# A change to a kernel

A Trainium2 kernel in raw Bass. Each change is traced through the code before it is run; then its result is given, and at the end why.

## The inputs

The reference program's inputs, by name, type and shape:

~~~text
L0_attn_x: float32 [4, 2048, 512]
L0_attn_W_kv_down: float32 [512, 128]
L0_attn_W_k_up: float32 [128, 512]
L0_attn_W_v_up: float32 [128, 512]
L0_attn_W_q: float32 [512, 512]
L0_attn_W_q_rope: float32 [512, 32]
L0_attn_W_k_rope: float32 [128, 32]
L0_attn_W_o: float32 [512, 512]
L0_ffn_W_r: float32 [512, 512]
L0_ffn_W_k: float32 [512, 512]
L0_ffn_W_v: float32 [512, 512]
L0_ffn_mu_r: float32 [512]
L0_ffn_mu_k: float32 [512]
L0_c: float32 [4, 512]
L0_wmod: float32 [512, 3072]
~~~

## The kernel

This version passes the check below. Parts that the changes do not touch are left out, as marked.

~~~python
from contextlib import ExitStack
import concourse.bass as bass
from concourse import mybir
F32 = mybir.dt.float32
F32R = mybir.dt.float32r
BF16 = mybir.dt.bfloat16
ALU = mybir.AluOpType
ACT = mybir.ActivationFunctionType
AX_X = mybir.AxisListType.X
P = 128
NB, T, D = 4, 2048, 512
NH, HD, DR = 16, 32, 32
DC = 128
CH = 512
NCH = NB * T // CH
TCH = T // CH
NC = D // P
TB = CH // P
GH = P // HD
NG = NH // GH
NU = NG * NB
SCALE = (HD + DR) ** -0.5
EPS = 1e-5
MASKED = -1e30
def as_f32(ap):
    return ap.bitcast(F32)
def waits(eng, *pairs):
    pairs = [(sem, v if isinstance(v, int) else eng.snap(v)) for sem, v in pairs]
    for sem, v in pairs:
        eng.wait_ge(sem, v)
def wait_alone(eng, sem, value, mark):
    eng.wait_ge(sem, value)
    eng.sem_inc(mark, 1)
def three_pass(mm, out, stat, mov, first=True, last=True):
    mm(out, stat[0], mov[0], start=first, stop=False)
    mm(out, stat[1], mov[0], start=False, stop=False)
    return mm(out, stat[0], mov[1], start=False, stop=last)
def setup(nc, keep, dram, scratch):
    with ExitStack() as ctx:
        sb = lambda n, s, d: ctx.enter_context(nc.sbuf_tensor("mod_" + n, s, d))
        sem = lambda n: ctx.enter_context(nc.semaphore("mod_" + n))
# ... lines 42 to 46 left out
        ps_col = ctx.enter_context(nc.psum_tensor("mod_ps_col", [P, 6 * NC, NB], F32))
        ps_row = ctx.enter_context(nc.psum_tensor("mod_ps_row", [NB, 2, D], F32))
# ... lines 49 to 80 left out
        def _(dve):
# ... lines 82 to 92 left out
            link(dve.tensor_scalar(e_t[:], e_t[:], 1.0, None, ALU.add))
            link(dve.reciprocal(e_t[:], e_t[:]))
            dve.tensor_tensor(s_t[:], c_t[:], e_t[:], ALU.mult).then_inc(s_ready, 1)
            dve.wait_ge(col_ready, 1)
            for part, (idx, plus) in enumerate(((0, 0.0), (1, 1.0), (3, 0.0), (4, 1.0))):
                for b in range(NB):
                    dve.tensor_scalar(keep["mod"][:, part, :, b * TCH:(b + 1) * TCH],
                                      ps_col[:, idx * NC:(idx + 1) * NC, b:b + 1].broadcast_to([P, NC, TCH]),
                                      plus, None, ALU.add)
# ... lines 102 to 105 left out
            link(dve.tensor_scalar(graw[:], graw[:], -1.0, None, ALU.add))
# ... lines 107 to 109 left out
        def _(pe):
            pe.wait_ge(w_in, 16)
            pe.wait_ge(s_ready, 1)
            for i in range(6 * NC):
                for c in range(NC):
                    mm = pe.matmul(ps_col[:, i, :], wmod[:, c, i * P:(i + 1) * P], s_t[:, c, :],
                                   start=(c == 0), stop=(c == NC - 1))
            mm.then_inc(col_ready, 1)
            for j, part in enumerate((2, 5)):
                for c in range(NC):
                    mm = pe.matmul(ps_row[:, j, :], s_t[:, c, :], wmod[:, c, part * D:(part + 1) * D],
                                   start=(c == 0), stop=(c == NC - 1))
            mm.then_inc(row_ready, 1)
def projection(nc, keep, dram, scratch):
    with ExitStack() as ctx:
        sb = lambda n, s, d: ctx.enter_context(nc.sbuf_tensor("prj_" + n, s, d))
        sem = lambda n: ctx.enter_context(nc.semaphore("prj_" + n))
# ... lines 127 to 149 left out
        ps_t = ctx.enter_context(nc.psum_tensor("prj_ps_t", [P, NC, CH], F32))
        ps = ctx.enter_context(nc.psum_tensor("prj_ps_proj", [P, 4, CH], F32))
# ... lines 152 to 162 left out
        IDX = {g: i for i, g in enumerate(GRP)}
        USES = [len(range(s, NGRP, 4)) for s in range(4)]
        HI = {g: i + 1 for i, g in enumerate(["c", "q0", "q1", "q2", "q3", "k0", "k1", "k2", "k3"])}
# ... lines 166 to 177 left out
        def _(sp):
# ... lines 179 to 194 left out
            to = {a: scratch[a].rearrange("(g n) p t -> n p g t", g=NG) for a in ("q_hi", "q_lo", "k_hi", "k_lo")}
            to_v = scratch["v"].rearrange("(g n) p m c -> n p g m c", g=NG)
            to_r = [[scratch[a].rearrange("(g n) p t -> n p g t", g=NG) for a in pr]
                    for pr in (("qr_hi", "kr_hi"), ("qr_lo", "kr_lo"))]
            def body(n, load_x, load_tab):
# ... lines 200 to 203 left out
                sp.dma_start(to["q_hi"][n], as_f32(q[0][:])).then_inc(st_q, 16)
# ... lines 205 to 208 left out
                sp.dma_start(to["q_lo"][n], as_f32(q[1][:])).then_inc(st_q, 16)
# ... lines 210 to 212 left out
                for j in range(2):
                    sp.dma_start(to_r[0][j][n], as_f32(rot[0][:, j, None, :]).broadcast_to([DR, NG, CH])).then_inc(st_r, 16)
                wait_alone(sp, rot_lo, 2 * n + 2, sp_mark)
                for j in range(2):
                    sp.dma_start(to_r[1][j][n], as_f32(rot[1][:, j, None, :]).broadcast_to([DR, NG, CH])).then_inc(st_r, 16)
                wait_alone(sp, hi_ready, len(HI) * n + HI["k3"], sp_mark)
                sp.dma_start(to["k_hi"][n], as_f32(k[0][:])).then_inc(st_k, 16)
                for g in ("k3", "k2", "k1", "k0"):
                    wait_alone(sp, *was_taken(g, n), sp_mark)
                sp.dma_start(to["k_lo"][n], as_f32(k[1][:])).then_inc(st_k, 16)
# ... lines 223 to 232 left out
        def _(dve):
            for t in taken:
                dve.sem_inc(t, 1)
            dve.wait_ge(w_in, 16 * 10)
            for i, (raw, (hi, lo)) in enumerate(weights):
                dve.wait_ge(w_hi, i + 1)
                dve.tensor_tensor(lo[:], raw[:], as_f32(hi[:]), ALU.subtract).then_inc(w_lo, 1)
            def layernorm(n):
# ... lines 241 to 247 left out
                dve.tensor_scalar(veps[:], mv[:, :, 1], EPS, None, ALU.add).then_inc(veps_done, 1)
            def normalise(n, reuse):
                dve.wait_ge(rstd_done, n + 1)
                if reuse:
                    dve.wait_ge(t_ready, NC * n)
                for m in range(TB):
                    dve.tensor_scalar(xn[:, m, :], x_sb[:, m, :], mv[:, m, 0:1], rstd[:, m:m + 1],
                                      ALU.subtract, ALU.mult).then_inc(xn_ready, 1)
            def modulate(n, reuse):
                for c in range(NC):
# ... lines 258 to 260 left out
                    dve.tensor_scalar(h_f[:, c, :], ps_t[:, c, :], keep["mod"][:, 1, c, bass.ds(n, 1)],
                                      keep["mod"][:, 0, c, bass.ds(n, 1)], ALU.mult, ALU.add).then_inc(hf_ready, 1)
            def rotate(g, j, n, reuse):
# ... lines 264 to 273 left out
                dve.tensor_tensor(rot_f[:, j, :], rot_a[:, j, :], rot_b[:, j, :], ALU.add).then_inc(rot_sum, 1)
            def low_part(g, dst, hi, n, store, per):
# ... lines 276 to 279 left out
                dve.tensor_tensor(dst, ps[:, b, :], as_f32(hi), ALU.subtract).then_inc(taken[b], 1)
            def body(n, nxt, reuse):
                rotate("qr", 0, n, reuse)
                low_part("c", ckv[1][:], ckv[0][:], n, None, 0)
                if nxt:
                    layernorm(n + 1)
                low_part("q0", q[1][:, 0, :], q[0][:, 0, :], n, st_q, 32)
                if nxt:
                    normalise(n + 1, True)
                for g in range(1, 3):
                    low_part(f"q{g}", q[1][:, g, :], q[0][:, g, :], n, st_q, 32)
                if nxt:
# ... lines 292 to 297 left out
            normalise(0, False)
# ... lines 299 to 304 left out
        def _(act):
            for s in (st_q, st_k, st_v, st_r):
                act.sem_inc(s, 1)
# ... lines 308 to 325 left out
            def body(n, nxt):
# ... lines 327 to 330 left out
                if nxt:
# ... lines 332 to 345 left out
        def _(pool):
            def inv_std(n):
                pool.wait_ge(veps_done, n + 1)
                pool.tensor_tensor(rstd[:], veps[:], keep["minus_half"][:], ALU.pow).then_inc(rstd_done, 1)
            def low_h(n):
                for c in range(NC):
                    pool.wait_ge(hhi_ready, NC * n + c + 1)
                    pool.tensor_tensor(h[1][:, c, :], h_f[:, c, :], as_f32(h[0][:, c, :]), ALU.subtract).then_inc(hlo_ready, 1)
            def low_rotary(j, n):
                pool.wait_ge(rot_hi, 2 * n + j + 1)
                pool.tensor_tensor(rot[1][:, j, :], rot_f[:, j, :], as_f32(rot[0][:, j, :]), ALU.subtract).then_inc(rot_lo, 1)
            def body(n, nxt):
                low_rotary(0, n)
                if nxt:
                    inv_std(n + 1)
                    low_h(n + 1)
                low_rotary(1, n)
            inv_std(0)
            low_h(0)
            with pool.Fori(0, NCH - 1) as n:
                body(n, True)
            body(NCH - 1, False)
        @block.tensor
        def _(pe):
            mm = pe.matmul
            def transposes(n, reuse):
                pe.wait_ge(xn_ready, TB * n + TB)
                if reuse:
                    pe.wait_ge(hf_ready, NC * n)
                for c in range(NC):
                    for m in range(TB):
                        last = pe.transpose(ps_t[:, c, m * P:(m + 1) * P], xn[:, m, c * P:(c + 1) * P], keep["ident_f"][:])
                    last.then_inc(t_ready, 1)
            def over_channels(g, w, lo_col, width, n):
                pe.wait_ge(*bank_free(g, n))
                for c in range(NC):
                    last = three_pass(mm, ps[0:width, IDX[g] % 4, :],
                                      [a[:, c, lo_col:lo_col + width] for a in w], [a[:, c, :] for a in h],
                                      first=(c == 0), last=(c == NC - 1))
                last.then_inc(grp_ready, 1)
            def from_latent(g, stat, mov, width, n):
                pe.wait_ge(*bank_free(g, n))
                three_pass(mm, ps[0:width, IDX[g] % 4, :], stat, mov).then_inc(grp_ready, 1)
            def body(n, nxt):
                pe.wait_ge(hlo_ready, NC * n + NC)
                over_channels("qr", w_qr, 0, 2 * DR, n)
                over_channels("c", w_down, 0, DC, n)
                for g in range(3):
                    over_channels(f"q{g}", w_q, g * P, P, n)
                if nxt:
                    transposes(n + 1, True)
                over_channels("q3", w_q, 3 * P, P, n)
                pe.wait_ge(*was_taken("c", n))
                from_latent("kr", [a[:] for a in w_kr], [a[:] for a in ckv], 2 * DR, n)
                for g in range(NG):
                    from_latent(f"k{g}", [a[:, 0, g * P:(g + 1) * P] for a in w_up], [a[:] for a in ckv], P, n)
                for m in range(TB):
                    from_latent(f"v{m}", [a[:, m * P:(m + 1) * P] for a in ckv], [a[:, 1, :] for a in w_up], P, n)
            pe.wait_ge(w_lo, len(weights))
            transposes(0, False)
            with pe.Fori(0, NCH - 1) as n:
                body(n, True)
            body(NCH - 1, False)
STEPS = [TB * (j + 1) for j in range(TCH)]
FIRST = [sum(STEPS[:j]) for j in range(TCH)]
NSTEP = sum(STEPS)
# ... lines 412 to 440 stand in the diff
        sb = lambda n, s, d: ctx.enter_context(nc.sbuf_tensor("att_" + n, s, d))
        sem = lambda n: ctx.enter_context(nc.semaphore("att_" + n))
        k_a = sb("k_a", [P, GH, T], F32R)
        k_b = sb("k_b", [2 * HD + 1, GH, T], F32R)
        q_a = [sb(f"q_a{j}", [P, GH, CH], F32R) for j in range(TCH)]
# ... lines 446 to 452 stand in the diff
        o_raw, rden, o_sb = (sb(n, [P, CH], F32) for n in ("o_raw", "rden", "o_sb"))
        ps_s = [ctx.enter_context(nc.psum_tensor(f"att_ps_s{i}", [P, CH], F32)) for i in range(SBANKS)]
        ps_o = ctx.enter_context(nc.psum_tensor("att_ps_o", [P, CH], F32))
        ps_d = ctx.enter_context(nc.psum_tensor("att_ps_d", [P, CH], F32))
        ps_m = ctx.enter_context(nc.psum_tensor("att_ps_m", [P, MBANKS, CH], F32))
        q_in = [sem(f"q_in{j}") for j in range(TCH)]
        k_in = [sem(f"k_in{j}") for j in range(TCH)]
        v_in = [sem(f"v_in{j}") for j in range(TCH)]
        m_in = [sem(f"m_in{j}") for j in range(TCH)]
# ... lines 462 to 472 stand in the diff
        max_ready = sem("max_ready")
# ... lines 474 to 492 stand in the diff
                return pv_done, NSTEP * u + FIRST[j] + STEPS[j] + RING
            return den_ready, len(CLOSED) * u + CLOSED.index(j) + 2
# ... lines 495 to 501 stand in the diff
            return NPIECE * (u - 1 if j < 2 else u) + NAHEAD + ORDER.index((j, "turn")) + 1
        sp_mark, dve_mark, pool_mark = sem("sp_mark"), sem("dve_mark"), sem("pool_mark")
        block = ctx.enter_context(nc.Block())
        @block.sync
        def _(sp):
            heads = {a: scratch[a].rearrange("n (h r) t -> n r h t", h=GH) for a in ("q_hi", "q_lo", "k_hi", "k_lo")}
            def rotary(a, i):
                return scratch[a][i][:, None, :].broadcast_to([DR, GH, CH])
            def load_q(u, j):
                i = TCH * u + j
                for row, src in ((0, heads["q_hi"][i]), (HD, rotary("qr_hi", i)),
                                 (2 * HD, heads["q_hi"][i]), (3 * HD, rotary("qr_hi", i))):
                    sp.dma_start(as_f32(q_a[j][row:row + HD, :, :]), src).then_inc(q_in[j], 16)
                for row, src in ((0, heads["q_lo"][i]), (HD, rotary("qr_lo", i))):
                    sp.dma_start(as_f32(q_b[j][row:row + HD, :, :]), src).then_inc(q_in[j], 16)
            def load_k(u, j):
                i = TCH * u + j
                for row, src in ((0, heads["k_hi"][i]), (HD, rotary("kr_hi", i)),
                                 (2 * HD, heads["k_lo"][i]), (3 * HD, rotary("kr_lo", i))):
# ... lines 521 to 526 stand in the diff
                wait_alone(sp, piece_taken, turned(u, j), sp_mark)
                sp.dma_start(as_f32(q_b[j][2 * HD:2 * HD + 1, :, :]).rearrange("o h (r t) -> o (h r) t", t=P),
                             as_f32(neg_max[:, j, :])).then_inc(m_in[j], 16)
            def store_o(u, j):
# ... lines 531 to 536 stand in the diff
                    if nxt:
                        wait_alone(sp, scores_ready, GH * (NSTEP * u + FIRST[j] + STEPS[j]), sp_mark)
                        load_q(u + 1, j)
                    store_o(u, j)
                if nxt:
                    for j in range(TCH):
                        wait_alone(sp, scores_ready, GH * (NSTEP * u + FIRST[TCH - 1] + TB * (j + 1)), sp_mark)
                        load_k(u + 1, j)
                        wait_alone(sp, pv_done, NSTEP * u + FIRST[TCH - 1] + TB * (j + 1) + RING, sp_mark)
                        load_v(u + 1, j)
                        if j == 1:
                            place_max(u + 1, 0)
                    load_q(u + 1, TCH - 1)
# ... lines 550 to 558 stand in the diff
            with sp.Fori(0, NU - 1) as u:
                body(u, True)
            body(NU - 1, False)
            sp.wait_ge(o_stored, 16 * NU * TCH + 1)
        @block.scalar
        def _(act):
            act.sem_inc(probs_ready, SBANKS)
            act.sem_inc(o_copied, 1)
            def exponentials(u, j, i):
                s = FIRST[j] + i
                c0 = max(0, i - TB * j) * P
                old = (s - RING) % NSTEP
                for hh in range(GH):
                    act.wait_ge(scores_ready, GH * (NSTEP * u + s) + hh + 1)
# ... lines 573 to 579 stand in the diff
            def take_output(u, j):
                act.wait_ge(pv_done, NSTEP * u + FIRST[j] + STEPS[j] + RING)
                act.wait_ge(o_ready, TCH * u + j + 1)
                act.copy(o_raw[:], ps_o[:]).then_inc(o_copied, 1)
            def body(u):
                for j in range(TCH):
                    for i in range(STEPS[j]):
                        exponentials(u, j, i)
                        if i == 0 and j:
                            take_output(u, j - 1)
                take_output(u, TCH - 1)
            with act.Fori(0, NU) as u:
                body(u)
        @block.vector
# ... lines 594 to 601 stand in the diff
                    j, seq, bank = item[0], NPIECE * u + place + n, (place + n) % MBANKS
                    dve.wait_ge(piece_ready, seq + 1)
                    if item[1] == "turn":
                        dve.tensor_scalar(neg_max[:, j, :], ps_m[0:GH * TB, bank, 0:P], -1.0, None,
                                          ALU.mult).then_inc(piece_taken, 1)
                        continue
                    _, hh, r, kc = item
                    width = CH if kc < j else (r + 1) * P
                    dve.tensor_reduce(piece_max[:, j, hh * TB + r, kc:kc + 1], ps_m[:, bank, 0:width], AX_X,
                                      ALU.max).then_inc(piece_taken, 1)
# ... lines 612 to 643 stand in the diff
                        place += len(part)
                        if n < len(extra):
                            extra[n]()
            maxima(0, AHEAD, 0)
            with dve.Fori(0, NU - 1) as u:
                body(u, True)
# ... lines 650 to 669 stand in the diff
        def _(pe):
            mm = pe.matmul
            pe.sem_inc(pv_done, RING)
            pe.wait_ge(ones_ready, 1)
            def loads(u):
                return 6 * 16 * (u + 1)
            def maximum(unit, item, place, u):
                j, bank = item[0], place % MBANKS
                if place >= MBANKS:
                    used = place - MBANKS
                    if NAHEAD <= place < NAHEAD + MBANKS:
                        used = max(used, max(p for p in range(NAHEAD, NAHEAD + NPIECE) if p % MBANKS == bank) - NPIECE)
                    pe.wait_ge(piece_taken, NPIECE * unit + used + 1)
                if item[1] == "turn":
                    pe.wait_ge(max_ready, TCH * u + j + 1)
                    pe.transpose(ps_m[0:GH * TB, bank, 0:P], row_max[:, j, :], keep["ident_f"][:]).then_inc(piece_ready, 1)
                    return
                _, hh, r, kc = item
# ... lines 688 to 697 stand in the diff
            def scores(u, j, i, hh):
                s = FIRST[j] + i
                at, bank = GH * s + hh, (GH * s + hh) % SBANKS
                c0 = max(0, i - TB * j) * P
                used = at - SBANKS if at >= SBANKS else max(k for k in range(GH * NSTEP) if k % SBANKS == bank) - GH * NSTEP
                need = [(probs_ready, GH * NSTEP * u + used + 1 + SBANKS)]
                if i == 0 and hh == 0:
                    need.append((m_in[j], 16 * u + 16))
                if i == TB * j and hh == 0:
                    need.append((k_in[j], loads(u)))
                waits(pe, *need)
                out = ps_s[bank]
                diagonal = i >= TB * j
                mm(out[:, c0:CH], k_a[:, hh, i * P:(i + 1) * P], q_a[j][:, hh, c0:CH], start=True, stop=False)
                last = mm(out[:, c0:CH], k_b[:, hh, i * P:(i + 1) * P], q_b[j][:, hh, c0:CH], start=False, stop=not diagonal)
                if diagonal:
                    last = mm(out[:, c0:c0 + P], keep["ident_b"][:], keep["mask_kq"][:], start=False, stop=True)
                last.then_inc(scores_ready, 1)
            def over_keys(out, stat, mov, start, stop, c0=0):
                for hh in range(GH):
                    last = mm(out[hh * HD:(hh + 1) * HD, c0:CH], stat(hh), mov[:, hh, c0:CH],
                              start=start, stop=stop, skip_group_check=True)
                return last
            ones = lambda hh: keep["ones32"][:]
            def weighted_values(u, j, i):
                s = FIRST[j] + i
                c0 = max(0, i - TB * j) * P
                pe.wait_ge(probs_ready, heads_ready(u, s, GH - 1))
                if i == 0:
                    pe.wait_ge(o_copied, TCH * u + j + 1)
                if i == TB * j:
                    pe.wait_ge(v_in[j], 16 * u + 16)
                last = over_keys(ps_o, lambda hh: v[:, i // TB, i % TB, hh * HD:(hh + 1) * HD], probs[s % RING],
                                 start=(i == 0), stop=(i == STEPS[j] - 1), c0=c0)
# ... lines 732 to 749 stand in the diff
                before = None
                for s in range(NSTEP + 1):
                    j, i = STEP_OF[s] if s < NSTEP else (TCH, 0)
                    parts = [lambda hh=hh: scores(u, j, i, hh) for hh in range(GH) if s < NSTEP]
                    if before:
                        parts.append(lambda: weighted_values(u, *before))
                    items = kept_items(s, nxt)
# ... lines 757 to 763 stand in the diff
                    before = (j, i)
            for place, item in enumerate(AHEAD):
                maximum(0, item, place, 0)
            with pe.Fori(0, NU - 1) as u:
                body(u, True)
            body(NU - 1, False)
def feedforward(nc, keep, dram, scratch, out):
    with ExitStack() as ctx:
        sb = lambda n, s, d: ctx.enter_context(nc.sbuf_tensor("ffn_" + n, s, d))
        sem = lambda n: ctx.enter_context(nc.semaphore("ffn_" + n))
        pair = lambda n, s: (sb(n + "_hi", s, F32R), sb(n + "_lo", s, F32R))
        w_o, w_r, w_k, w_v = (pair(n, [P, NC, D]) for n in ("w_o", "w_r", "w_k", "w_v"))
        mu = sb("mu", [P, 2, NC], F32)
        gate = sb("gate", [P, NB, 2, D], F32)
        att_f = sb("att_f", [P, NG, CH], F32)
        att = pair("att", [P, NG, CH])
        x_sb = sb("x_sb", [P, TB, D], F32)
        x1 = sb("x1", [P, TB, D], F32)
        x1_kept = sb("x1_kept", [P, TB, D], F32)
        stats = sb("stats", [P, TB, 6], F32)
        mv = sb("mv", [P, TB, 2], F32)
        veps = sb("veps", [P, TB], F32)
        rstd = sb("rstd", [P, TB], F32)
        h2 = sb("h2", [P, NC, 1 + CH], F32)
        diff = sb("diff", [P, NC, CH], F32)
        mix_f = sb("mix_f", [P, 2, 2, CH], F32)
        mix_r, mix_k = pair("mix_r", [P, NC, CH]), pair("mix_k", [P, NC, CH])
        gate_r = sb("gate_r", [P, TB, D], F32)
        relu = sb("relu", [P, 2, CH], F32)
        act_f = sb("act_f", [P, 2, CH], F32)
        ps_t = ctx.enter_context(nc.psum_tensor("ffn_ps_t2", [P, NC, CH], F32))
        ps = ctx.enter_context(nc.psum_tensor("ffn_ps_ffn", [P, 4, CH], F32))
        xn = diff
        kact = att
        w_in, w_turned, w_hi, w_lo, mu_in, gate_in = (
            sem(n) for n in ("w_in", "w_turned", "w_hi", "w_lo", "mu_in", "gate_in"))
        att_in, x_in, y_stored = sem("att_in"), sem("x_in"), sem("y_stored")
        att_hi, att_lo = sem("att_hi"), sem("att_lo")
        grp_ready = sem("grp_ready")
        taken = [sem(f"taken{s}") for s in range(4)]
        x1_ready, x1_copied = sem("x1_ready"), sem("x1_copied")
        bn_done, mv_done, veps_done, rstd_done = sem("bn_done"), sem("mv_done"), sem("veps_done"), sem("rstd_done")
        xn_ready, t_ready, h2_ready, carry_ready = sem("xn_ready"), sem("t_ready"), sem("h2_ready"), sem("carry_ready")
        diff_ready, mix_ready, mix_hi, mix_lo = sem("diff_ready"), sem("mix_ready"), sem("mix_hi"), sem("mix_lo")
        gate_ready, relu_ready, actf_ready, act_hi, act_lo = (
            sem(n) for n in ("gate_ready", "relu_ready", "actf_ready", "act_hi", "act_lo"))
        y_ready = sem("y_ready")
        GRP = [f"{a}{i}" for a in "rokv" for i in range(4)]
        IDX = {g: i for i, g in enumerate(GRP)}
        def skipped(g, n):
            return 1 if isinstance(n, int) and n == NCH - 1 and g[0] in "kv" else 0
        def ready(g, n):
            return grp_ready, 16 * n + IDX[g] + 5 - 4 * skipped(g, n)
        def bank_free(g, n):
            return taken[IDX[g] % 4], 4 * n + IDX[g] // 4 + 1 - skipped(g, n)
        def was_taken(g, n):
            return taken[IDX[g] % 4], 4 * n + IDX[g] // 4 + 2 - skipped(g, n)
        def o_ready(m, n):
            return (grp_ready, m + 1) if isinstance(n, int) and n == 0 else ready(f"o{m}", n - 1)
        def o_taken(m, n):
            return (taken[m], 1) if isinstance(n, int) and n == 0 else was_taken(f"o{m}", n - 1)
        sp_mark, dve_mark, pool_mark = sem("sp_mark"), sem("dve_mark"), sem("pool_mark")
        block = ctx.enter_context(nc.Block())
        @block.sync
        def _(sp):
# ... lines 829 to 835 left out
            for i, name in enumerate(("w_o", "w_r", "w_k", "w_v")):
# ... lines 837 to 847 left out
            def body(n, ahead):
                if ahead:
# ... lines 850 to 861 left out
        def _(dve):
            dve.sem_inc(x1_copied, 1)
            dve.sem_inc(y_ready, 1)
            dve.memset(h2[:], 0.0).then_inc(carry_ready, 1)
            dve.wait_ge(w_hi, 1)
            dve.tensor_tensor(w_o[1][:], att_f[:], as_f32(w_o[0][:]), ALU.subtract).then_inc(w_lo, 1)
            for i, w in enumerate((w_r, w_k, w_v)):
                dve.wait_ge(w_hi, i + 2)
                dve.tensor_tensor(w[1][:], ps_t[:], as_f32(w[0][:]), ALU.subtract).then_inc(w_lo, 1)
            dve.wait_ge(mu_in, 32)
            dve.wait_ge(gate_in, 16)
            def attention_out(n):
                b = n // TCH
                dve.wait_ge(x1_copied, TB * n + 1)
                for m in range(TB):
                    dve.wait_ge(*o_ready(m, n))
                    dve.tensor_tensor(x1[:, m, :], ps[:, m, :], gate[:, bass.ds(b, 1), 0, :].rearrange("p o d -> p (o d)"),
                                      ALU.mult).then_inc(taken[m], 1)
            def layernorm(n):
# ... lines 881 to 887 left out
                dve.tensor_scalar(veps[:], mv[:, :, 1], EPS, None, ALU.add).then_inc(veps_done, 1)
            def normalise(n):
                dve.wait_ge(rstd_done, n + 1)
                for m in range(TB):
                    dve.tensor_scalar(xn[:, m, :], x1[:, m, :], mv[:, m, 0:1], rstd[:, m:m + 1],
                                      ALU.subtract, ALU.mult).then_inc(xn_ready, 1)
            def modulate(n, reuse):
# ... lines 895 to 900 left out
                for c in range(NC):
                    dve.wait_ge(t_ready, NC * n + c + 1)
                    dve.tensor_scalar(h2[:, c, 1:1 + CH], ps_t[:, c, :], keep["mod"][:, 3, c, bass.ds(n, 1)],
                                      keep["mod"][:, 2, c, bass.ds(n, 1)], ALU.mult, ALU.add).then_inc(h2_ready, 1)
            def mix(n, c):
# ... lines 906 to 908 left out
                for j in range(2):
                    dve.scalar_tensor_tensor(out=mix_f[:, c % 2, j, :], in0=diff[:, c, :], scalar=mu[:, j, c:c + 1],
                                             in1=h2[:, c, 0:CH], op0=ALU.mult, op1=ALU.add).then_inc(mix_ready, 1)
            def mix_low(n, c):
                for j, dst in enumerate((mix_r, mix_k)):
                    dve.wait_ge(mix_hi, 2 * NC * n + 2 * c + j + 1)
                    dve.tensor_tensor(dst[1][:, c, :], mix_f[:, c % 2, j, :], as_f32(dst[0][:, c, :]),
# ... lines 916 to 925 left out
            def body(n, nxt):
                if nxt:
# ... lines 928 to 931 left out
                if nxt:
                    normalise(n + 1)
                    modulate(n + 1, True)
                for c in range(NC):
                    value_out(n, c)
                    if nxt:
# ... lines 938 to 940 left out
                if nxt:
# ... lines 942 to 944 left out
            normalise(0)
# ... lines 946 to 953 left out
        def _(act):
            act.sem_inc(y_stored, 1)
            act.wait_ge(w_in, 16)
            act.copy(w_o[0][:], att_f[:]).then_inc(w_hi, 1)
            for i, w in enumerate((w_r, w_k, w_v)):
# ... lines 959 to 964 left out
            def mix_high(n):
                for c in range(NC):
                    for j, dst in enumerate((mix_r, mix_k)):
# ... lines 968 to 977 left out
            def body(n, nxt):
                if nxt:
# ... lines 980 to 994 left out
                if nxt:
# ... lines 996 to 1002 left out
        def _(pool):
            def low_attention(n):
                for g in range(NG):
                    pool.wait_ge(att_hi, NG * n + g + 1)
                    pool.tensor_tensor(att[1][:, g, :], att_f[:, g, :], as_f32(att[0][:, g, :]), ALU.subtract).then_inc(att_lo, 1)
            def residual(n):
                for m in range(TB):
                    pool.wait_ge(x_in, 16 * n + 16)
                    pool.wait_ge(*o_taken(m, n))
                    pool.tensor_tensor(x1[:, m, :], x1[:, m, :], x_sb[:, m, :], ALU.add).then_inc(x1_ready, 1)
# ... lines 1013 to 1020 left out
            def body(n, nxt):
                b = n // TCH
                if nxt:
# ... lines 1024 to 1028 left out
                if nxt:
                    residual(n + 1)
                    inv_std(n + 1)
                for m in range(NC):
                    pool.wait_ge(act_hi, NC * n + m + 1)
                    pool.tensor_tensor(kact[1][:, m, :], act_f[:, m % 2, :], as_f32(kact[0][:, m, :]), ALU.subtract).then_inc(act_lo, 1)
                if nxt:
                    shift(n + 1)
                for m in range(TB):
                    pool.wait_ge(*was_taken(f"v{m}", n))
                    pool.wait_ge(x1_copied, TB * n + m + 2)
                    pool.tensor_tensor(x1_kept[:, m, :], x1_kept[:, m, :], gate_r[:, m, :], ALU.add).then_inc(y_ready, 1)
# ... lines 1041 to 1049 left out
        def _(pe):
            mm = pe.matmul
            def token_rows(g, act_pair, w, m, n):
                pe.wait_ge(*bank_free(g, n))
                for c in range(NC):
                    last = three_pass(mm, ps[:, m, :], [a[:, c, m * P:(m + 1) * P] for a in act_pair],
                                      [a[:, c, :] for a in w], first=(c == 0), last=(c == NC - 1))
                last.then_inc(grp_ready, 1)
            def attention_out(n, reuse):
                pe.wait_ge(att_lo, NG * n + NG)
                for m in range(TB):
                    if reuse:
                        pe.wait_ge(*bank_free(f"o{m}", n - 1))
                    for c in range(NG):
                        last = three_pass(mm, ps[:, m, :], [a[:, c, m * P:(m + 1) * P] for a in att],
                                          [a[:, c, :] for a in w_o], first=(c == 0), last=(c == NG - 1))
                    last.then_inc(grp_ready, 1)
            def transposes(n, reuse):
# ... lines 1068 to 1070 left out
                for c in range(NC):
                    for m in range(TB):
                        last = pe.transpose(ps_t[:, c, m * P:(m + 1) * P], xn[:, m, c * P:(c + 1) * P], keep["ident_f"][:])
                    last.then_inc(t_ready, 1)
            def keys(m, n):
                pe.wait_ge(*bank_free(f"k{m}", n))
                for c in range(NC):
                    last = three_pass(mm, ps[:, m, :], [a[:, c, m * P:(m + 1) * P] for a in w_k],
                                      [a[:, c, :] for a in mix_k], first=(c == 0), last=(c == NC - 1))
                last.then_inc(grp_ready, 1)
            def body(n, nxt):
# ... lines 1082 to 1084 left out
                if nxt:
                    attention_out(n + 1, True)
                for m in range(NC):
                    keys(m, n)
                if nxt:
# ... lines 1090 to 1093 left out
            for i in range(3):
                pe.wait_ge(w_in, 16 * (i + 2))
                pe.wait_ge(w_lo, i + 1)
                for c in range(NC):
                    for m in range(NC):
                        last = pe.transpose(ps_t[:, c, m * P:(m + 1) * P], att_f[:, m, c * P:(c + 1) * P], keep["ident_f"][:])
                    last.then_inc(w_turned, 1)
# ... lines 1101 to 1106 left out
def rope_table():
    import numpy as np
    inv_freq = (np.float32(1.0) / np.float32(10000.0) ** (np.arange(0, DR, 2, dtype=np.float32) / np.float32(DR))).astype(np.float32)
    angle = np.outer(np.arange(T, dtype=np.float32), inv_freq).astype(np.float32).T
# ... lines 1111 to 1114 left out
def adaln_block(nc, dram, out):
# ... lines 1116 to 1118 left out
    scratch = {a: scratch_of("s_" + a, (slots, P, CH)) for a in ("q_hi", "q_lo", "k_hi", "k_lo", "o")}
    scratch["v"] = scratch_of("s_v", (slots, P, TB, P))
    scratch["gate"] = scratch_of("s_gate", (NB, 2, D))
    for a in ("qr_hi", "qr_lo", "kr_hi", "kr_lo"):
        scratch[a] = scratch_of("s_" + a, (slots, DR, CH))
    with ExitStack() as ctx:
        sb = lambda n, s, d: ctx.enter_context(nc.sbuf_tensor(n, s, d))
        keep = {
            "ident_f": sb("ident_f", [P, P], F32), "ident_b": sb("ident_b", [P, P], BF16),
            "mask_kq": sb("mask_kq", [P, P], BF16), "mask_qk": sb("mask_qk", [P, P], BF16),
            "ones32": sb("ones32", [P, HD], F32), "minus_half": sb("minus_half", [P, TB], F32),
# ... lines 1130 to 1142 left out
def kernel(**inputs):
# ... lines 1144 to 1149 left out
    for short, name in _INS.items():
# ... lines 1151 to 1156 left out
    out = nc.dram_tensor("out_dram", (NB, T, D), _mybir.dt.float32, kind="ExternalOutput").ap()
# ... lines 1158 to 1160 left out
~~~

## The check

Each version is built for the chip and then run in the instruction-level simulator with its race detector on. The run must end, and the outputs must be finite and agree with the reference within bounds. A version can fail by a data race, a semaphore race, a deadlock, NaN or inf, wrong values, a read of memory that it has not written, or a refusal by the build. The simulator fills memory that was never written with NaN and refuses most reads of bytes that still belong to an earlier tile.

## Change 1, to the kernel above

~~~diff
--- before.py
+++ after.py
@@ -412,29 +412,36 @@
 RING = 4
 SBANKS = 3
 MBANKS = 3
-SHARE_OF = ("TTTT", "GGGGTGGG", "GGGTGGGTGGGG", "GGVVGVGTGGTGGGGG")
+SHARE_OF = ("TTTT", "GGGTGGGG", "GGGTGGTGGTGG", "GGGTGGTGGTGGTGGG")
 def step_width(s):
     j = max(j for j in range(TCH) if FIRST[j] <= s)
     return CH - max(0, s - FIRST[j] - TB * j) * P
-def sum_shares(who):
+def sum_shares():
     out = []
     for j, owners in enumerate(SHARE_OF):
-        mine = [i for i, o in enumerate(owners) if o == who]
+        mine = [i for i, o in enumerate(owners) if o == "G"]
         if mine:
             out += [(j, (mine[0], mine[1]))] + [(j, (i,)) for i in mine[2:]]
     return out
 def max_pieces(j):
     return [(j, hh, r, kc) for kc in range(j + 1) for hh in range(GH) for r in range(TB)]
+def for_next(item):
+    return item[0] < 2 or (item[0] == 2 and item[-1] == 0)
 def max_schedule():
     plan = {s: [] for s in range(NSTEP + 1)}
-    for j, steps, turn in ((2, range(0, 10), 11), (3, range(10, 22), 23), (0, range(30, 33), 34), (1, range(33, NSTEP), NSTEP)):
-        items, seen, done = max_pieces(j), 0, 0
+    pieces = [max_pieces(j) for j in range(TCH)]
+    own = [it for it in pieces[2] if not for_next(it)] + pieces[3]
+    ahead = [it for it in pieces[2] if for_next(it)] + pieces[0] + pieces[1]
+    for items, steps in ((own, range(1, 22)), (ahead, range(23, NSTEP))):
+        seen, done = 0, 0
         for s in steps:
             seen += step_width(s)
             upto = len(items) * seen // sum(map(step_width, steps))
             plan[s] += items[done:upto]
             done = upto
-        plan[turn].append((j, "turn"))
+    for j in range(TCH):
+        last = max(s for s in plan if pieces[j][-1] in plan[s])
+        plan[last + 1].append((j, "turn"))
     return plan
 def attention(nc, keep, scratch):
     with ExitStack() as ctx:
@@ -446,7 +453,8 @@
         q_b = [sb(f"q_b{j}", [2 * HD + 1, GH, CH], F32R) for j in range(TCH)]
         v = sb("v", [P, TCH, TB, P], F32)
         probs = [sb(f"probs{i}", [P, GH, CH], F32) for i in range(RING)]
-        sum_v, sum_g = (sb(n, [P, GH, CH], F32) for n in ("sum_v", "sum_g"))
+        k_next = sb("k_next", [P, GH, CH], F32R)
+        sum_g = sb("sum_g", [P, GH, CH], F32)
         piece_max = sb("piece_max", [P, TCH, GH * TB, TCH], F32)
         row_max = sb("row_max", [P, TCH, GH * TB], F32)
         neg_max = sb("neg_max", [GH * TB, TCH, P], F32R)
@@ -462,11 +470,11 @@
         scores_ready = sem("scores_ready")
         probs_ready = sem("probs_ready")
         pv_done = sem("pv_done")
-        sum_dve = sem("sum_dve")
-        sum_pool = sem("sum_pool")
+        sum_added = sem("sum_added")
         o_copied = sem("o_copied")
         den_ready = sem("den_ready")
         rden_ready = sem("rden_ready")
+        kn_in = sem("kn_in")
         o_ready = sem("o_ready")
         o_stored = sem("o_stored")
         piece_ready, piece_taken = sem("piece_ready"), sem("piece_taken")
@@ -474,19 +482,16 @@
         ones_ready = sem("ones_ready")
         PLAN = max_schedule()
         ORDER = [item for s in range(NSTEP + 1) for item in PLAN[s]]
-        AHEAD = max_pieces(0) + [(0, "turn")] + max_pieces(1) + [(1, "turn")]
+        AHEAD = (max_pieces(0) + [(0, "turn")] + max_pieces(1) + [it for it in max_pieces(2) if for_next(it)]
+                 + [(1, "turn")])
         NPIECE = len(ORDER)
         assert NSTEP % RING == 0
         NAHEAD = len(AHEAD)
-        SHARES = {who: sum_shares(who) for who in "VG"}
-        SUM_SEM, SUM_PER = {"V": sum_dve, "G": sum_pool}, {"V": 2, "G": 1}
-        PER_UNIT = {who: SUM_PER[who] * len(SHARES[who]) for who in "VG"}
+        SHARES = sum_shares()
         def heads_ready(u, s, hh):
             return GH * (NSTEP * u + s) + hh + 1 + SBANKS
         def summed(u, j, i):
-            who = SHARE_OF[j][i]
-            at = next(n for n, (jj, steps) in enumerate(SHARES[who]) if jj == j and i in steps)
-            return SUM_SEM[who], PER_UNIT[who] * (u + 1) + SUM_PER[who] * (at + 1)
+            return len(SHARES) * (u + 1) + next(n for n, (jj, steps) in enumerate(SHARES) if jj == j and i in steps) + 1
         CLOSED = [j for j in range(TCH) if set(SHARE_OF[j]) != {"T"}]
         def denominators_ready(u, j):
             if j not in CLOSED:
@@ -495,7 +500,7 @@
         DEN_AT = {min(FIRST[j] + STEPS[j] + 1, NSTEP): j for j in range(TCH)}
         STEP_OF = [(j, i) for j in range(TCH) for i in range(STEPS[j])]
         def kept_items(s, nxt):
-            return [it for it in PLAN[s] if nxt or it[0] >= 2]
+            return [it for it in PLAN[s] if nxt or not for_next(it)]
         def turned(u, j):
             if isinstance(u, int) and u == 0 and j < 2:
                 return AHEAD.index((j, "turn")) + 1
@@ -521,6 +526,11 @@
                     sp.dma_start(as_f32(k_a[row:row + HD, :, j * CH:(j + 1) * CH]), src).then_inc(k_in[j], 16)
                 for row, src in ((0, heads["k_hi"][i]), (HD, rotary("kr_hi", i))):
                     sp.dma_start(as_f32(k_b[row:row + HD, :, j * CH:(j + 1) * CH]), src).then_inc(k_in[j], 16)
+            def load_k_next(u):
+                i = TCH * u
+                for row, src in ((0, heads["k_hi"][i]), (HD, rotary("kr_hi", i)),
+                                 (2 * HD, heads["k_lo"][i]), (3 * HD, rotary("kr_lo", i))):
+                    sp.dma_start(as_f32(k_next[row:row + HD, :, :]), src).then_inc(kn_in, 16)
             def load_v(u, j):
                 sp.dma_start(v[:, j, :, :], scratch["v"][TCH * u + j]).then_inc(v_in[j], 16)
             def place_max(u, j):
@@ -531,6 +541,8 @@
                 wait_alone(sp, o_ready, TCH * u + j + 2, sp_mark)
                 sp.dma_start(scratch["o"][TCH * u + j], o_sb[:]).then_inc(o_stored, 16)
             def body(u, nxt):
+                if nxt:
+                    load_k_next(u + 1)
                 for j in range(TCH - 1):
                     if j >= 1:
                         place_max(u, j + 1)
@@ -550,9 +562,10 @@
                 store_o(u, TCH - 1)
                 if nxt:
                     place_max(u + 1, 1)
+            load_k_next(0)
             for j in range(TCH):
+                load_q(0, j)
                 load_k(0, j)
-                load_q(0, j)
                 load_v(0, j)
             place_max(0, 0)
             place_max(0, 1)
@@ -573,7 +586,7 @@
                     if hh == 0:
                         need = [(pv_done, NSTEP * u + s + 1)]
                         if SHARE_OF[STEP_OF[old][0]][STEP_OF[old][1]] != "T":
-                            need.append(summed(u if s >= RING else u - 1, *STEP_OF[old]))
+                            need.append((sum_added, summed(u if s >= RING else u - 1, *STEP_OF[old])))
                         waits(act, *need)
                     act.activation(probs[s % RING][:, hh, c0:CH], ps_s[(GH * s + hh) % SBANKS][:, c0:CH], ACT.Exp,
                                    scale=SCALE).then_inc(probs_ready, 1)
@@ -594,8 +607,7 @@
         def _(dve):
             dve.sem_inc(o_ready, 1)
             dve.sem_inc(o_stored, 1)
-            dve.sem_inc(sum_dve, PER_UNIT["V"])
-            dve.sem_inc(rden_ready, 1)
+            dve.sem_inc(rden_ready, TB)
             dve.memset(as_f32(k_b[2 * HD:2 * HD + 1, :, :]), 1.0).then_inc(ones_ready, 1)
             def maxima(u, items, place):
                 for n, item in enumerate(items):
@@ -612,32 +624,22 @@
                     if item == max_pieces(j)[-1]:
                         dve.wait_ge(piece_taken, seq + 1)
                         dve.tensor_reduce(row_max[:, j, :], piece_max[:, j, :, 0:j + 1], AX_X, ALU.max).then_inc(max_ready, 1)
+            def invert(u, j, r):
+                if r == 0:
+                    dve.wait_ge(*denominators_ready(u, j))
+                dve.reciprocal(rden[:, r * P:(r + 1) * P], ps_d[:, r * P:(r + 1) * P]).then_inc(rden_ready, 1)
             def normalise(u, j):
-                dve.wait_ge(*denominators_ready(u, j))
-                dve.reciprocal(rden[:], ps_d[:]).then_inc(rden_ready, 1)
-                waits(dve, (rden_ready, TCH * u + j + 2), (o_copied, TCH * u + j + 2), (o_stored, 16 * (TCH * u + j) + 1))
+                waits(dve, (rden_ready, TB * (TCH * u + j + 2)), (o_copied, TCH * u + j + 2), (o_stored, 16 * (TCH * u + j) + 1))
                 dve.tensor_tensor(o_sb[:], o_raw[:], rden[:], ALU.mult).then_inc(o_ready, 1)
-            def add_up(u, j, steps, hp):
-                acc = sum_v[:, 2 * hp:2 * hp + 2, :]
-                s = FIRST[j] + steps[-1]
-                c0 = CH - step_width(s)
-                new = probs[s % RING][:, 2 * hp:2 * hp + 2, c0:CH]
-                dve.wait_ge(probs_ready, heads_ready(u, s, 2 * hp + 1))
-                if len(steps) == 2:
-                    first = probs[(FIRST[j] + steps[0]) % RING][:, 2 * hp:2 * hp + 2, :]
-                    dve.tensor_tensor(acc, first, new, ALU.add).then_inc(sum_dve, 1)
-                else:
-                    dve.wait_ge(sum_dve, summed(u, j, steps[0])[1] - 2)
-                    dve.tensor_tensor(acc[:, :, c0:CH], acc[:, :, c0:CH], new, ALU.add).then_inc(sum_dve, 1)
             def body(u, nxt):
                 place = NAHEAD
-                shares = {FIRST[j] + x[-1] + 1: (j, x) for j, x in SHARES["V"]}
+                extras = {s: [] for s in range(NSTEP + 1)}
+                for s, j in DEN_AT.items():
+                    for r in range(TB):
+                        extras[min(s + r // 2, NSTEP)].append(lambda j=j, r=r: invert(u, j, r))
+                    extras[min(s + 1, NSTEP)].append(lambda j=j: normalise(u, j))
                 for s in range(NSTEP + 1):
-                    items, extra = kept_items(s, nxt), []
-                    if s in shares:
-                        extra = [lambda hp=hp: add_up(u, *shares[s], hp) for hp in range(2)]
-                    if s in DEN_AT:
-                        extra.append(lambda: normalise(u, DEN_AT[s]))
+                    items, extra = kept_items(s, nxt), extras[s]
                     for n in range(len(extra) + 1):
                         part = items[len(items) * n // (len(extra) + 1):len(items) * (n + 1) // (len(extra) + 1)]
                         maxima(u, part, place)
@@ -650,20 +652,20 @@
             body(NU - 1, False)
         @block.gpsimd
         def _(pool):
-            pool.sem_inc(sum_pool, PER_UNIT["G"])
+            pool.sem_inc(sum_added, len(SHARES))
             pool.sem_inc(den_ready, 1)
             def body(u):
-                for j, steps in SHARES["G"]:
+                for j, steps in SHARES:
                     s = FIRST[j] + steps[-1]
                     c0 = CH - step_width(s)
                     new = probs[s % RING][:, :, c0:CH]
                     pool.wait_ge(probs_ready, heads_ready(u, s, GH - 1))
                     if len(steps) == 2:
                         pool.wait_ge(den_ready, len(CLOSED) * u + CLOSED.index(j) + 1)
-                        pool.tensor_tensor(sum_g[:], probs[(FIRST[j] + steps[0]) % RING][:], new, ALU.add).then_inc(sum_pool, 1)
+                        pool.tensor_tensor(sum_g[:], probs[(FIRST[j] + steps[0]) % RING][:], new, ALU.add).then_inc(sum_added, 1)
                     else:
-                        pool.wait_ge(sum_pool, summed(u, j, steps[0])[1] - 1)
-                        pool.tensor_tensor(sum_g[:, :, c0:CH], sum_g[:, :, c0:CH], new, ALU.add).then_inc(sum_pool, 1)
+                        pool.wait_ge(sum_added, summed(u, j, steps[0]) - 1)
+                        pool.tensor_tensor(sum_g[:, :, c0:CH], sum_g[:, :, c0:CH], new, ALU.add).then_inc(sum_added, 1)
             with pool.Fori(0, NU) as u:
                 body(u)
         @block.tensor
@@ -688,10 +690,13 @@
                 if hh == 0 and r == 0:
                     if kc == 0:
                         pe.wait_ge(q_in[j], loads(u))
-                    pe.wait_ge(k_in[kc], loads(u))
+                    if for_next(item) and kc == 0:
+                        pe.wait_ge(kn_in, 4 * 16 * (u + 1))
+                    else:
+                        pe.wait_ge(k_in[kc], loads(u))
                 width = CH if kc < j else (r + 1) * P
-                last = mm(ps_m[:, bank, 0:width], q_a[j][:, hh, r * P:(r + 1) * P], k_a[:, hh, kc * CH:kc * CH + width],
-                          start=True, stop=(kc < j))
+                keys = k_next[:, hh, 0:width] if for_next(item) and kc == 0 else k_a[:, hh, kc * CH:kc * CH + width]
+                last = mm(ps_m[:, bank, 0:width], q_a[j][:, hh, r * P:(r + 1) * P], keys, start=True, stop=(kc < j))
                 if kc == j:
                     last = mm(ps_m[:, bank, width - P:width], keep["ident_b"][:], keep["mask_qk"][:], start=False, stop=True)
                 last.then_inc(piece_ready, 1)
@@ -732,18 +737,15 @@
                 if SHARE_OF[j][i] == "T":
                     first = i == SHARE_OF[j].index("T")
                     if first:
-                        pe.wait_ge(rden_ready, TCH * u + j + 1)
+                        pe.wait_ge(rden_ready, TB * (TCH * u + j + 1))
                     last = over_keys(ps_d, ones, probs[s % RING], start=first,
                                      stop=(j not in CLOSED and i == STEPS[j] - 1), c0=c0)
                 last.then_inc(pv_done, 1)
             def close_denominators(u, j):
                 if "T" not in SHARE_OF[j]:
-                    pe.wait_ge(rden_ready, TCH * u + j + 1)
-                owners = [o for o in "VG" if o in SHARE_OF[j]]
-                waits(pe, *[summed(u, j, SHARE_OF[j].rindex(o)) for o in owners])
-                for o in owners:
-                    last = over_keys(ps_d, ones, {"V": sum_v, "G": sum_g}[o],
-                                     start=("T" not in SHARE_OF[j] and o == owners[0]), stop=(o == owners[-1]))
+                    pe.wait_ge(rden_ready, TB * (TCH * u + j + 1))
+                pe.wait_ge(sum_added, summed(u, j, SHARE_OF[j].rindex("G")))
+                last = over_keys(ps_d, ones, sum_g, start=("T" not in SHARE_OF[j]), stop=True)
                 last.then_inc(den_ready, 1)
             def body(u, nxt):
                 place = NAHEAD
@@ -757,7 +759,7 @@
                     for n, part in enumerate(parts):
                         part()
                         for it in items[len(items) * n // len(parts):len(items) * (n + 1) // len(parts)]:
-                            maximum(u, it, place, u if it[0] >= 2 else u + 1)
+                            maximum(u, it, place, u + 1 if for_next(it) else u)
                             place += 1
                     if DEN_AT.get(s) in CLOSED:
                         close_denominators(u, DEN_AT[s])
~~~

### Trace

1. Hunks in order.
- Constants and planner: `SHARE_OF`, `sum_shares()`, new `for_next`, `max_schedule`; they set `PLAN`, `ORDER`, `SHARES`.
- Buffers: `sum_v` goes, `k_next` [P, GH, CH] F32R comes.
- Semaphores: `sum_dve`/`sum_pool` become `sum_added`; `kn_in` is new.
- `AHEAD`, `summed`, `kept_items`: new lists and counts.
- SP: `load_k_next`, called before the units and, if `nxt`, at the head of `body`; `load_q` moves ahead of `load_k`.
- ACT: the wait uses `sum_added`.
- DVE: `rden_ready` is primed with TB; `invert` works in four column pieces; `normalise` is split off; `add_up` goes; `extras` are spread over steps.
- Pool: renamed semaphore.
- PE: `maximum` reads `k_next`; `rden_ready` waits scale by TB; `close_denominators` has one owner.

2. Sizes. STEPS = 4, 8, 12, 16; FIRST = 0, 4, 12, 24; NSTEP = 40. `sum_v` and `k_next` are both 4 * 512 * 4 = 8 KiB per partition, so space is unchanged.

3. Shares. The G lists give 6 + 8 + 11 = 25 entries. Pool primes `sum_added` with 25, and `summed` gives 25(u+1) + n + 1. ACT at s = 0..3 asks for unit u-1: for u = 0 that is n + 1 <= 25, met by the prime. The first pair of each j is steps 0 and 1, both full width. Pool orders each later add by `pool.wait_ge(sum_added, summed(u, j, steps[0]) - 1)`. This closes.

4. Denominator flags. `SHARE_OF[j].index("T")` is 0, 3, 3, 3, all with c0 = 0, so `start` covers 512 columns in each quadrant. Closing with `sum_g` uses start=False, stop=True. Before the first T of j, `pe.wait_ge(rden_ready, TB * (TCH * u + j + 1))` equals the prime of 4 plus four pieces for each earlier j. The counts agree.

5. Is `k_next` overwritten while PE still reads it? `load_k_next(u + 1)` starts body u. SP's preceding wait is in `place_max(u, 1)`, on `piece_taken` up to the (1, "turn") item. In both `AHEAD` and the plan, the j = 2, kc = 0 pieces and j = 1 pieces come before that turn, so their maxima have been taken. `kn_in` has 4 DMAs per unit and the wait is 64(u+1). The rows 0, 32, 64, 96 fill all 128 partitions. This closes.

6. Startup. The 66 `AHEAD` items need q 0..2, k_next and k 0..1, all loaded without a wait on PE's maxima. The j = 2, kc = 0 items of unit u+1 begin at s = 23: seen = 1 of 59, 64 * 1 // 59 = 1 item, placed after the fifth part, so after the scores of step 23. SP's `load_q(u + 1, 2)` waits for exactly those scores. No cycle there.

7. Plan counts. In units of 128 columns the widths are 3, 2, 1 for s = 1..3; 4 each for 4..7; 4, 3, 2, 1 for 8..11; 4 each for 12..19; 4, 3 for 20, 21. The total is 71. `own` has 32 + 64 = 96 items. After s = 12, seen = 36 and 96 * 36 // 71 = 48. After s = 13, seen = 40 and 96 * 40 // 71 = 54. `plan[13]` therefore holds 6 pieces. The j = 2 turn: item 31 falls in s = 8 (29 done after s = 7, 35 after s = 8), so the turn is at 9. The j = 3 turn is at 22. Nothing joins `plan[13]`, and none of its items is `for_next`, so `kept_items` keeps 6.

8. Does a denominator wait sit wrongly among the pieces at s = 13? `DEN_AT` is {5: 0, 13: 1, 25: 2, 40: 3}. `extras[min(s + r // 2, NSTEP)]` puts r = 0, 1 of j = 1 at 13, and r = 2, 3 and `normalise` at 14. So `extras[13]` has two entries and DVE splits six items into 6 * 1 // 3 = 2, then 2, then 2. DVE takes two pieces, at places p and p+1, then runs `invert(u, 1, 0)`, whose first line is `dve.wait_ge(*denominators_ready(u, j))`: `den_ready` >= 3u + 2.

9. Who supplies it? With a prime of 1 and three closes per unit, 3u + 2 is the close of j = 1 in this unit. On PE that is `if DEN_AT.get(s) in CLOSED:` after the loop over all parts of s = 13, so after all six `maximum` calls of that step.

10. Can PE issue all six? PE has five parts, and `len(items) * n // len(parts)` gives bounds 0, 1, 2, 3, 4, 6. `maximum` at place p+5 has `used = place - MBANKS` = p+2 and waits `piece_taken` >= NPIECE*u + p + 3. The special range NAHEAD..NAHEAD+2 is far behind (49 or more own places earlier), so `used` is not raised. DVE's reduce on place q brings the count to NPIECE*u + q + 1. With p and p+1 taken the count is NPIECE*u + p + 2, one short. Places p+2, p+3, p+4 pass, since they need p-1, p, p+1; place p+5 does not.

11. The cycle: PE waits for DVE to reduce place p+2; DVE has that reduce behind `invert(u, 1, 0)`; that waits for `close_denominators(u, 1)`, which is behind the blocked `maximum` on PE. The Trainium skill's page on PSUM states that VectorE's queue is strict FIFO, and its page on TensorE that matmuls stay in program order, so neither side can go round. No other engine increments `piece_taken` or `den_ready` in the printed lines apart from Pool's prime of 1.

12. Test the arithmetic against the earlier version. There j = 3 had 64 items over steps 10..21, 42 width units: 64 * 11 // 42 - 64 * 7 // 42 = 16 - 10 = 6 at s = 13. No V share ends at step 12, since V occurs only in j = 3, so there was one extra, `normalise`. The split was 3 and 3: DVE took through p+2 first, and p+5 could issue. Three banks exactly covered the rest. The new split leaves four pieces behind the wait, one more than MBANKS, so the method agrees with that version passing.

13. Other closing steps. At s = 5 there are 18 - 13 = 5 items, but j = 0 waits on `pv_done` of step 3, which PE issues at s = 4; no cycle. At s = 25 the ahead list gives 64 * 9 // 59 - 64 * 5 // 59 = 9 - 5 = 4; DVE takes one first and three remain, which fits. At s = 40 only the (1, "turn") item is present, a single bank. Only s = 13 overflows.

14. Weighing. The sums, the priming counts and the reuse of `k_next` close. The cycle at s = 13 of u = 0 rests on program order and counts alone, so it holds on every schedule and comes before any output is stored for j = 1. The forecast is a deadlock between PE and DVE: two pieces taken, three in banks, the sixth waiting, and the denominator close behind it.

Verdict before the run: it deadlocks (chance of passing: 3 in 100).

### Result

The version deadlocked.

~~~text
DeadlockException: Deadlock detected!
simulate(): machine quiescent with 9 timeline(s) still parked — deadlock:
  Core 0: PE waits for DVE, DVE waits for PE.
  The program has branches, so an instruction said to be still to come may never run.
  Core 0: PE is stuck at I-4987 (Matmult, kernel.py:699): att_piece_taken (Sem169) is 117 and must be >= 118. DVE I-2781 (TensorReduce, kernel.py:622) adds 1 on each pass of its loop, and DVE is stuck in that loop at I-3012; 261 more instructions would add to it.
  Core 0: DVE is stuck at I-3012 (Reciprocal, kernel.py:630): att_den_ready (Sem163) is 1 and must be >= 2. PE I-4996 (Matmult, kernel.py:723) would add 1, but comes 5 instructions after I-4987, where PE is stuck; 5 more instructions would add to it.
  Core 0: PL is stuck at I-3857 (TensorTensor, kernel.py:665): att_den_ready (Sem163) is 1 and must be >= 2. PE I-4996 (Matmult, kernel.py:723) would add 1, but comes 5 instructions after I-4987, where PE is stuck; 5 more instructions would add to it.
  Core 0: ACT is stuck at I-2021 (RegisterAlu, just before kernel.py:591): att_scores_ready (Sem158) is 56 and must be >= 57. PE I-4254 (Matmult, kernel.py:719) adds 1 on each pass of its loop, and PE is stuck in that loop at I-4987; 319 more instructions would
~~~

## Trying a fix

Steps 8 to 11 found it. With p = 66 + 48 + 1 = 115, PE's `att_piece_taken` wait of 118 is p + 3, and 117 is p + 2. DVE's `att_den_ready` wait, 1 against 2, is `invert(u, 1, 0)`; Pool is parked on that same count.

~~~diff
--- before.py
+++ after.py
@@ -637,6 +637,6 @@
                 for s, j in DEN_AT.items():
                     for r in range(TB):
-                        extras[min(s + r // 2, NSTEP)].append(lambda j=j, r=r: invert(u, j, r))
-                    extras[min(s + 1, NSTEP)].append(lambda j=j: normalise(u, j))
+                        extras[min(s + 1 + r // 2, NSTEP)].append(lambda j=j, r=r: invert(u, j, r))
+                    extras[min(s + 2, NSTEP)].append(lambda j=j: normalise(u, j))
                 for s in range(NSTEP + 1):
                     items, extra = kept_items(s, nxt), extras[s]
~~~

DVE now takes every piece of the closing step before it waits for the close, so PE reaches it. Only step 40 is clamped, with one turn item. The risk is lateness: the last piece of `rden` comes at steps 7, 15 and 27, while PE's next first T runs at 8, 16 and 28, so that holds. `normalise` stays behind its four pieces. A hidden race elsewhere in the change remains possible. Chance of passing: 85 in 100.

The patched version failed with a data race.

~~~text
RaceCondition: Single-core race (core 0)
WRITE(att_rden) without proper synchronization with prior op READ(att_rden) which is DVE instruction #3552, but this WRITE is only synchronized with DVE instructions through #3551.
Prior Instruction I-3754 : DVE TensorTensor wait:S[att_o_stored]>=993 out=[dt.float32@att_o_sb_set:[[512, 128], [1, 512]]] in=[dt.float32@att_o_raw_set:[[512, 128], [1, 512]], dt.float32@att_rden_set:[[512, 128], [1, 512]]] op=AluOpType.mult  update:S[att_o_ready]++1
Current Instruction I-3756 : DVE Reciprocal wait:S[att_den_ready]>=49 out=[dt.float32@att_rden_set:[[512, 128], [1, 128]]] in=[dt.float32@att_ps_d_set:[[512, 128], [1, 128]]]  update:S[att_rden_ready]++1
~~~

### A second try, on top of the first

The deadlock is gone, and a race it hid shows. The READ waits 993 = 16 * 62 + 1, so it is `normalise(15, 2)`; the WRITE waits 49 = 3 * 15 + 4, so it is `invert(15, 3, 0)`. In the last unit no piece is kept from step 23 on, so between steps 27 and 40 nothing on DVE waits on that TensorTensor or anything after it. Before the change, `add_up` waited on `sum_dve` at step 30, for an add issued after `normalise`; removing it exposed the overwrite of `rden`. A repair must order r = 0 after the preceding `normalise`. `o_ready` counts exactly that: its prime of 1 plus TCH * u + j earlier calls. Waiting in `invert` covers every j and the unit boundary.

~~~diff
--- before.py
+++ after.py
@@ -627,5 +627,5 @@
             def invert(u, j, r):
                 if r == 0:
-                    dve.wait_ge(*denominators_ready(u, j))
+                    waits(dve, denominators_ready(u, j), (o_ready, TCH * u + j + 1))
                 dve.reciprocal(rden[:, r * P:(r + 1) * P], ps_d[:, r * P:(r + 1) * P]).then_inc(rden_ready, 1)
             def normalise(u, j):
~~~

For u = 15, j = 3 the wait is 64, reached by the prime and 63 `normalise` calls, the last being the reader named in the message. All were issued earlier on DVE, so the wait closes no cycle; no later increment can fill the count, because DVE itself makes them afterwards. Pieces r = 1 to 3 follow the same wait. The run had already reached the last unit, which leaves little for another hidden fault. Chance of passing: 90 in 100.

The patched version passed the check.

The pass confirms both patches together: no deadlock, and no race on `rden`. The patched version was not run on a chip. The `o_ready` wait cures the race: it orders each `invert` call with r = 0 behind the preceding `normalise`, whose count DVE supplies itself. No run tested it without the moved `extras`. Except at the clamped step 40, the patch gives up a step: `invert` and `normalise` come one step later than the change placed them.

## Why change 1 failed

A wait on another engine may leave at most `MBANKS` pieces behind it if the awaited increment comes after those pieces on the producer's queue. In the passing kernel `normalise` was the one extra at that step, and the 3, 3 split kept within this.

The rule comes from the code's counts and from the Trainium skill's pages: VectorE is strict FIFO and matmuls stay in program order. A chip would therefore hang too (not run).

The second fault has its own rule: the check wants an overwrite ordered by a wait or an explicit drain after the earlier read, even where both are on DVE. No run shows that a chip would meet this fault.

The trace in hindsight. The forecast was right, and steps 8 to 11 decided it. Step 6 is false in "need q 0..2, k_next and k 0..1": every kc = 0 piece of `AHEAD` reads `k_next`, and the first of them for each j waits on `kn_in`, so of `k_a` only chunk 1 is needed; its conclusion stands. Step 3 is false in "ACT at s = 0..3 asks for unit u-1" for s = 0: there `old` is 36, which is step 12 of j = 3, a "T", so ACT adds no `sum_added` wait; only s = 1..3 ask, and its conclusion stands. The trace missed the second fault: step 4 checks PE's waits on `rden_ready`, but no step asks what orders DVE's own overwrite of `rden` once `add_up` is gone. The first result settles that PE cannot pass the sixth piece of step 13. It does not test the later steps or the reads of the reloaded `k_next`. The patched version passes with those reads and with the extras of step 40 placed as the change left them; its split at s = 25 is another one, so the count of trace step 13 there stays untested.

To carry over. When work that waits on another engine is moved or split among bank-consuming items, recount the items left behind the first wait and compare them with the number of banks, if the awaited increment comes after those items on the producer's queue. When a change removes an instruction, ask also which other reads and writes its wait was ordering.
